# A change to a kernel

A Trainium2 kernel in Tile. Each change is traced through the code before it is run; then its result is given, and at the end why.

## The inputs

From the reference program:

~~~python
kernel_name = 'mk_decoder_preln_d1_seqx_r4_e81e9e'
~~~

The reference program's inputs, by name, type and shape:

~~~text
x: float32 [16, 256, 256]
ctx_1024: float32 [16, 256, 256]
L0_attn_W_qkv: float32 [16, 256, 48]
L0_attn_W_out: float32 [16, 16, 256]
L0_xattn_ifgate_w: float32 [16, 768]
L0_xattn_ifgate_b: float32 [16]
L0_xattn_outnorm_w: float32 [256]
L0_ffn_router_w: float32 [256, 8]
L0_ffn_router_b: float32 [8]
L0_ffn_expert_up: float32 [8, 1024, 256]
L0_ffn_expert_down: float32 [8, 256, 1024]
~~~

## The kernel

This version passes the check below. Parts that the changes do not touch are left out, as marked.

~~~python
import math
from contextlib import ExitStack
import numpy as np
import concourse.bass as bass
import concourse.tile as tile
from concourse import mybir
from concourse.bass_utils import run_bass_kernel_spmd
from concourse.masks import make_identity
from concourse._compat import with_exitstack
F32 = mybir.dt.float32
I32 = mybir.dt.int32
SP, PE, ACT = mybir.EngineType.SP, mybir.EngineType.PE, mybir.EngineType.Activation
AF = mybir.ActivationFunctionType
ALU = mybir.AluOpType
AX = mybir.AxisListType
PSUM = bass.MemoryType.PSUM
P = 128
B, S, D = 16, 256, 256
NA, HA = 16, 16
NQ = NA // 4
NX, HX = 8, 32
E, FF = 8, 1024
SC = S // P
DC = D // P
FC = FF // P
GB = 8
UB = 4
TB = 256
HP = 32
PB = 3
UT = UB * SC
EARLY = 2
SUB = TB // P
REGION = B * S
TOKENS = B * S
ROW = D + E + 1
def halves(u):
    return (2 * u * UB * S - E * (P - 1)) // P + 1
HALF = [halves(1)]
PAIR = [(halves(2) - HALF[0] - E) // 2]
PAIR.append((halves(3) - HALF[0] - 2 * PAIR[0] - E) // 2)
PAIR.append((halves(4) - HALF[0] - 2 * sum(PAIR) - E) // 2)
HALF.append((2 * TOKENS + E * (P - 1)) // P - HALF[0] - 2 * sum(PAIR))
FIRST = HALF[0]
SECOND = FIRST + PAIR[0]
THIRD = SECOND + PAIR[1]
NBLK = THIRD + PAIR[2] + HALF[1]
GAP = 12
UPS = 3
AHEAD = 4
CAP = 15.0
LN_EPS = 1e-5
NORM_EPS = 1e-6
BACKEND_EPS = 5e-5
@with_exitstack
def decoder_layer(
    ctx: ExitStack,
# ... lines 58 to 70 left out
):
    nc = tc.nc
    const = ctx.enter_context(tc.tile_pool(name="const", bufs=1))
    xpool = ctx.enter_context(tc.tile_pool(name="x", bufs=1))
    dram = ctx.enter_context(tc.tile_pool(name="dram", bufs=1, space=bass.MemoryType.DRAM))
    nc.scalar.preload_act_table_set("natural_log_exp_and_others")
    xs = []
    for g in range(B // GB):
        xg = xpool.tile([P, GB, SC, ROW], F32, tag=f"x{g}", name=f"x{g}")
        xs.append(xg)
    def load(b):
        nc.sync.dma_start(out=xs[b // GB][:, b % GB, :, :D], in_=x[b].rearrange("(c p) d -> p c d", p=P))
    def xtile(b, c):
        return xs[b // GB][:, b % GB, c, :D]
    ident = const.tile([P, P], F32, name="ident")
    make_identity(nc, ident)
    ones = const.tile([P, P], F32, name="ones")
    nc.gpsimd.memset(ones, 1.0)
    earlier = const.tile([P, P], F32, name="earlier")
    nc.gpsimd.affine_select(
        out=earlier, in_=ones, compare_op=ALU.is_ge, fill=0.0, base=-1, pattern=[[1, P]], channel_multiplier=-1
    )
    mask_a = const.tile([P, SC, P], F32, name="mask_a")
    nc.gpsimd.memset(mask_a, 0.0)
    nc.gpsimd.affine_select(
        out=mask_a, in_=mask_a, compare_op=ALU.is_ge, fill=1e10, base=0,
        pattern=[[0, SC], [-1, P]], channel_multiplier=1,
    )
    gain = const.tile([P, D], F32, name="gain")
    wrout_sb = const.tile([P, DC, E], F32, name="wrout_sb")
    brout_sb = const.tile([P, E], F32, name="brout_sb")
    def counted(shape, pattern, base, by_partition, name):
        i = const.tile(shape, I32, name=f"{name}_i")
        nc.gpsimd.iota(i, pattern=pattern, base=base, channel_multiplier=by_partition)
        f = const.tile(shape, F32, name=name)
        nc.gpsimd.tensor_copy(f, i)
        return f
    regions = counted([P, E], [[REGION, E]], 0, 0, "regions")
    numbers = counted([P, SUB, E], [[P, SUB], [0, E]], 0, 1, "numbers")
# ... lines 110 to 112 left out
    token = counted([P, B * SC], [[P, B * SC]], 0, 1, "token")
    for g in range(B // GB):
        nc.gpsimd.tensor_copy(
            xs[g][:, :, :, D + E].rearrange("p b c -> p (b c)"), token[:, g * GB * SC : (g + 1) * GB * SC]
        )
    table = dram.tile([E * REGION + TB, ROW], F32, tag="table", name="table")
    acc = dram.tile([TOKENS + TB, D], F32, tag="acc", name="acc")
    free = const.tile([P, E], F32, name="free")
    nc.vector.tensor_copy(free, regions)
    given = const.tile([P, E], F32, name="given")
    nc.vector.memset(given, 0.0)
    def statistics(b, mv, rstd):
        for c in range(SC):
            st = lstm.tile([P, 6], F32, tag="st", name="st", bufs=4)
            nc.vector.bn_stats(st, xtile(b, c))
            nc.vector.bn_aggr(mv[:, c, :], st)
        nc.vector.tensor_scalar(rstd, mv[:, :, 1], LN_EPS, None, ALU.add)
        nc.scalar.activation(rstd, rstd, AF.Ln)
        nc.scalar.activation(rstd, rstd, AF.Exp, scale=-0.5)
    def normalized(xn, b, mv, rstd, engine=nc.gpsimd):
        for c in range(SC):
            engine.tensor_scalar(
                xn[:, c, :], xtile(b, c), mv[:, c, 0:1], rstd[:, c : c + 1], ALU.subtract, ALU.mult
            )
    def transposed(pool, src):
        ps = pool.tile([P, DC, S], F32, tag="t", name="ps_t")
        for dc in range(DC):
            for c in range(SC):
                nc.tensor.transpose(ps[:, dc, c * P : (c + 1) * P], src(c, dc), ident)
        return ps
    mixers = ExitStack()
    lstm = mixers.enter_context(tc.tile_pool(name="lstm", bufs=2))
    ps_t = ctx.enter_context(tc.tile_pool(name="ps_t", bufs=2, space=PSUM))
    attention = ExitStack()
    ps_p = attention.enter_context(tc.tile_pool(name="ps_p", bufs=3, space=PSUM))
    singles = []
    def bank(shape, name):
        if singles:
            return singles[0].tile(shape, F32, tag="s", name=name)
        ps = ps_p.tile([P, 2, 512], F32, tag="s", name=name)[:, 0, : math.prod(shape[1:])]
        if len(shape) == 3:
            return ps.rearrange("p (a b) -> p a b", a=shape[1])
        if len(shape) == 4:
            return ps.rearrange("p (a b c) -> p a b c", a=shape[1], b=shape[2])
        return ps
    def four(name):
        if singles:
            tiles = [singles[0].tile([P, 3 * P], F32, tag="s", name=name) for _ in range(4)]
            return tiles, [(slice(h, h + 1), t[:, None, :]) for h, t in enumerate(tiles)]
        pairs_ = [ps_p.tile([P, 2, 512], F32, tag="s", name=name)[:, :, : 3 * P] for _ in range(2)]
        return [p[:, h, :] for p in pairs_ for h in range(2)], [
            (slice(2 * j, 2 * j + 2), p) for j, p in enumerate(pairs_)
        ]
    att = attention.enter_context(tc.tile_pool(name="att", bufs=2, side="right"))
    big = attention.enter_context(tc.tile_pool(name="big", bufs=1, side="right"))
    extra = const.tile([P, 1], F32, name="extra")
    nc.vector.tensor_reduce(extra, ident.rearrange("p (g h) -> p g h", h=HP)[:, :, HA], AX.X, ALU.add)
    ks = []
    for i in range(2):
        kt = big.tile([P, NQ, S], F32, tag=f"kt{i}", name=f"kt{i}")
        nc.vector.tensor_copy(kt.rearrange("p q s -> p (q s)"), extra.to_broadcast([P, NQ * S]))
        ks.append(kt)
    wqk_in = lstm.tile([P, DC, 2 * NA * HA], F32, tag="mb", name="wqk_in")
    wv_sb = big.tile([P, DC, NA * HA], F32, tag="wv_sb", name="wv_sb")
    wout_sb = lstm.tile([P, 2, D], F32, tag="xn", name="wout_sb", bufs=3)
# ... lines 178 to 187 left out
    wqk_sb = big.tile([P, DC, NA, 2, HA], F32, tag="wqk_sb", name="wqk_sb")
# ... lines 189 to 194 left out
    for i in range(2):
        v = big.tile([P, SC, NA, HP], F32, tag=f"v{i}", name=f"v{i}")
# ... lines 197 to 199 left out
    for i in range(2):
        m = big.tile([P, SC, HP], F32, tag=f"mxs{i}", name=f"mxs{i}")
        nc.gpsimd.memset(m, 0.0)
        mxs.append(m)
    wq = const.tile([P, SC, NA], F32, name="wq")
    def output_sums():
        ps = ps_t.tile([P, D], F32, tag="t", name="ps_wsum")
        for c in range(2):
            nc.tensor.matmul(ps, lhsT=ones, rhs=wout_sb[:, c, :], start=c == 0, stop=c == 1)
        own = const.tile([P, P // NA], F32, name="own")
        nc.vector.tensor_reduce(own, ident.rearrange("p (i l) -> p i l", l=NA), AX.X, ALU.add)
        for c in range(SC):
            wsel = big.tile([P, NA, P // NA], F32, tag="wsel", name="wsel")
# ... lines 213 to 216 left out
            nc.vector.tensor_reduce(wq[:, c, :], wsel, AX.X, ALU.add)
    def step(f, *args):
        return lambda: f(*args)
    seq, quads = {}, {}
    def start1(b):
        mv = lstm.tile([P, SC, 2], F32, tag="mv1", name="mv1")
        rstd = lstm.tile([P, SC], F32, tag="rstd1", name="rstd1")
        statistics(b, mv, rstd)
        xn = lstm.tile([P, SC, D], F32, tag="xn", name="xn", bufs=3)
        normalized(xn, b, mv, rstd, nc.gpsimd if b else nc.vector)
        seq[b] = {"xn": xn}
    def turn1(b):
        xn = seq[b]["xn"]
        ps = transposed(ps_t, lambda c, dc: xn[:, c, dc * P : (dc + 1) * P])
        xnt = att.tile([P, DC, S], F32, tag="xnt", name="xnt", bufs=1)
        nc.scalar.copy(xnt, ps)
        seq[b]["xnt"] = xnt
    def project(b, half):
        xnt = seq[b]["xnt"]
        if half == 0:
            seq[b]["qt"] = att.tile([P, NQ, S], F32, tag="qt", name="qt")
        ps = ps_t.tile([P, 2, S], F32, tag="t", name="ps_qk")
# ... lines 239 to 248 left out
        part = slice(2 * half, 2 * half + 2)
# ... lines 250 to 255 left out
    def project_v(b):
        xnt = seq[b]["xnt"]
        ps = ps_t.tile([P, SC, D], F32, tag="t", name="ps_v")
        for c in range(SC):
            for dc in range(DC):
                nc.tensor.matmul(
                    ps[:, c, :], lhsT=xnt[:, dc, c * P : (c + 1) * P], rhs=wv_sb[:, dc, :],
                    start=dc == 0, stop=dc == DC - 1,
                )
        nc.scalar.copy(vs[b % 2][:, :, :, :HA], ps.rearrange("p c (n h) -> p c n h", n=NA))
    def rows(h):
        return slice(HP * h, HP * h + HP)
    def diagonals(p):
        for block in (p[:, :, :P], p[:, :, S:]):
            nc.gpsimd.affine_select(
                out=block, in_=block, compare_op=ALU.is_ge, fill=0.0, base=0,
                pattern=[[0, 4], [1, P]], channel_multiplier=-1,
            )
    def maxima(k):
        b, quad = divmod(k, NQ)
        qt, kt, mx = seq[b]["qt"], ks[b % 2], mxs[k % 2]
        ps = [ps_p.tile([P, 2, 512], F32, tag="s", name="ps_s") for _ in range(2)]
        def channels(h):
            return slice(HP * h, HP * h + HA)
# ... lines 280 to 289 left out
        less = att.tile([P, 4, SC, P], F32, tag="less", name="less", bufs=1)
        off = att.tile([P, 4], F32, tag="off", name="off")
# ... lines 292 to 300 left out
        rowed = att.tile([P, SC, HP], F32, tag="rowed", name="rowed")
# ... lines 302 to 309 left out
    def weights(k):
        b, quad = divmod(k, NQ)
        kt, qt = ks[b % 2], seq[b]["qt"]
        p = att.tile([P, 4, 3 * P], F32, tag="p", name="p", bufs=PB)
        quads[k]["p"] = p
        ps, parts_ = four("ps_st")
        for h in range(4):
            nc.tensor.matmul(
                ps[h][:, :S], lhsT=kt[rows(h), quad, :P], rhs=qt[rows(h), quad, :], start=True, stop=True
            )
        for h in range(4):
            nc.tensor.matmul(
                ps[h][:, S:], lhsT=kt[rows(h), quad, P:], rhs=qt[rows(h), quad, P:], start=True, stop=True
            )
        for part, x_ in parts_:
            nc.scalar.activation(p[:, part, :], x_, AF.Exp, scale=1.0 / math.sqrt(HA))
        diagonals(p)
    def values(k):
        b, quad = divmod(k, NQ)
        p, v = quads[k]["p"], vs[b % 2]
        if quad == 0:
            seq[b]["avt"] = att.tile([P, NQ, S], F32, tag="avt", name="avt", bufs=1)
        pa = ps_t.tile([P, S], F32, tag="t", name="ps_av")
        for h in range(4):
            nc.tensor.matmul(
                pa[rows(h), :], lhsT=v[:, 0, 4 * quad + h, :], rhs=p[:, h, :S], start=True, stop=False,
                tile_position=(0, HP * h), skip_group_check=True,
            )
        for h in range(4):
            nc.tensor.matmul(
                pa[rows(h), P:], lhsT=v[:, 1, 4 * quad + h, :], rhs=p[:, h, S:], start=False, stop=True,
                tile_position=(0, HP * h), skip_group_check=True,
            )
        nc.scalar.copy(seq[b]["avt"][:, quad, :], pa)
        del quads[k]
    def by_token(b):
        avt = seq[b]["avt"]
        for c in range(SC):
            ps = ps_t.tile([P, NA, HP], F32, tag="t", name="ps_o")
# ... lines 349 to 353 left out
            rs = att.tile([P, NA], F32, tag="rs", name="rs")
            nc.vector.reciprocal(rs, ps[:, :, HA])
            nc.vector.tensor_tensor(rs, rs, wq[:, c, :], ALU.mult)
            nc.vector.tensor_tensor(
                avs[b // GB][:, c, :, b % GB, :].rearrange("p h n -> p n h"),
                ps[:, :, :HA], rs[:, :, None].to_broadcast([P, NA, HA]), ALU.mult,
            )
        del seq[b]
    def reorder(g):
        outs = {}
        def gather(c, h0):
            if h0 == 0:
                outs[c] = lstm.tile([P, P, HA], F32, tag="mb", name="o")
            ps = bank([P, P, 4], "ps_r")
            for h in range(4):
                nc.tensor.transpose(
                    ps[:, :, h], avs[g][:, c, h0 + h, :, :].rearrange("p b n -> p (b n)"), ident
                )
            nc.scalar.copy(outs[c][:, :, h0 : h0 + 4], ps)
        def spread(c, i0, sc):
            ps = bank([P, 4, GB, NA], "ps_x")
            for i in range(4):
                nc.tensor.transpose(
                    ps[:, i].rearrange("p b n -> p (b n)"),
                    outs[c][:, (i0 + i) * NA + sc * 8 :, :][:, :8, :].rearrange("p l h -> p (l h)"),
                    ident,
                )
            at = c * 8 + i0
            dst = xs[g][:, :, sc, :D].rearrange("p b (n i) -> p b n i", i=NA)[:, :, :, at : at + 4]
            nc.vector.tensor_tensor(dst, ps.rearrange("p i b n -> p b n i"), dst, ALU.add)
        gathers = [step(gather, c, h0) for c in range(SC) for h0 in range(0, HA, 4)]
        spreads = [step(spread, c, i0, sc) for c in range(SC) for i0 in (0, 4) for sc in range(SC)]
        return gathers, spreads
    wg = lstm.tile([P, 2 * DC, 2, HP], F32, tag="wg", name="wg", bufs=1)
    nc.gpsimd.memset(wg, 0.0)
    wg_in = lstm.tile([P, 3 * DC, 2 * NX], F32, tag="wg_in", name="wg_in", bufs=1)
    nc.sync.dma_start(out=wg_in, in_=wgate)
# ... lines 391 to 394 left out
    bg = lstm.tile([P, 2], F32, tag="bg", name="bg", bufs=1)
    nc.gpsimd.memset(bg, 0.0)
    for j in range(UB):
        nc.sync.dma_start(out=bg[HP * j : HP * j + NX, :], in_=bgate.rearrange("(i n) -> n i", i=2))
    nc.vector.tensor_scalar(bg, bg, 2.0 / CAP, None, ALU.mult)
    less_cap = lstm.tile([P, 1], F32, tag="less_cap", name="less_cap", bufs=1)
    nc.gpsimd.memset(less_cap, -CAP)
    sumcol = lstm.tile([P, HP], F32, tag="sumcol", name="sumcol", bufs=1)
    nc.gpsimd.memset(sumcol, 0.0)
    nc.gpsimd.memset(sumcol[:, :1], 1.0)
    mix, unit = {}, {}
    def load2(b):
        cin = lstm.tile([P, SC, D], F32, tag="cin", name="cin", bufs=UB + 2)
        nc.sync.dma_start(out=cin, in_=cx[b].rearrange("(c p) d -> p c d", p=P))
        mix.setdefault(b, {})["cin"] = cin
    def quick(b):
        return nc.vector if b >= GB else nc.gpsimd
    def start2(b):
        mv = lstm.tile([P, SC, 2], F32, tag="mv2", name="mv2")
        rstd = lstm.tile([P, SC], F32, tag="rstd2", name="rstd2")
        statistics(b, mv, rstd)
        xn = lstm.tile([P, SC, D], F32, tag="xn", name="xn2", bufs=3)
        normalized(xn, b, mv, rstd, quick(b))
        mix.setdefault(b, {})["xn"] = xn
    def turn2(b):
        m = mix[b]
        m["qt"] = lstm.tile([P, DC, S], F32, tag="qt2", name="qt2", bufs=UB + 1)
        m["ct"] = lstm.tile([P, DC, S], F32, tag="ct2", name="ct2", bufs=UB + 1)
        ps = transposed(ps_t, lambda c, dc: m["cin"][:, c, dc * P : (dc + 1) * P])
        nc.vector.tensor_copy(m["ct"], ps)
        ps = transposed(ps_t, lambda c, dc: m["xn"][:, c, dc * P : (dc + 1) * P])
        nc.scalar.copy(m["qt"], ps)
    def gates(u):
        pg = ps_t.tile([P, 2, S], F32, tag="t", name="ps_g")
        for i in range(2):
            for k in range(2 * DC):
                for j in range(UB):
                    m = mix[u * UB + j]
                    nc.tensor.matmul(
                        pg[rows(j), i, :], lhsT=wg[:, k, i, :], rhs=m["qt" if k < DC else "ct"][:, k % DC, :],
                        start=k == 0, stop=k == 2 * DC - 1, tile_position=(0, HP * j), skip_group_check=True,
                    )
        r = lstm.tile([P, 2, S], F32, tag="r", name="r", bufs=1)
# ... lines 438 to 444 left out
        cs = lstm.tile([P, S], F32, tag="cs", name="cs", bufs=1)
        nc.vector.tensor_tensor_scan(cs, ones[:, :1].to_broadcast([P, S]), nl, 0.0, ALU.mult, ALU.add)
        a = lstm.tile([P, S], F32, tag="a", name="a", bufs=1)
        nc.vector.scalar_tensor_tensor(a, r[:, 0, :], -2.0 * CAP, cs, ALU.mult, ALU.add)
        mm = lstm.tile([P, S], F32, tag="mm", name="mm", bufs=1)
        nc.vector.tensor_tensor_scan(mm, a, a, -3.0e38, ALU.max, ALU.max)
        unit[u] = a, cs, mm
    def gates_out(u):
        a, cs, mm = unit[u]
        scratch = dram.tile([UB, NX, S], F32, tag=f"mm{u}", name=f"mm{u}")
        for j in range(UB):
            nc.sync.dma_start(out=scratch[j], in_=mm[HP * j : HP * j + NX, :])
        nc.vector.tensor_tensor(cs, cs, mm, ALU.subtract)
        unit[u] = a, cs, scratch
    def gates_by_token(u):
        a, cs, scratch = unit[u]
        ps = ps_t.tile([P, 2, SC, P], F32, tag="t", name="ps_g2")
        for i, rowed in enumerate((a, cs)):
            for c in range(SC):
                nc.tensor.transpose(ps[:, i, c, :], rowed[:, c * P : (c + 1) * P], ident)
        at = lstm.tile([P, SC, UB, NX], F32, tag="at", name="at")
        em = lstm.tile([P, SC, UB, NX], F32, tag="em", name="em")
        ps = ps.rearrange("p i c (j h) -> p i c j h", h=HP)[:, :, :, :, :NX]
        nc.vector.tensor_copy(at, ps[:, 0])
        nc.scalar.activation(em, ps[:, 1], AF.Exp, bias=less_cap[:, 0:1])
        nc.vector.tensor_scalar(em, em, BACKEND_EPS, None, ALU.add)
        unit[u] = at, em, scratch
    def maxima2(b):
        mb = lstm.tile([P, NX, S], F32, tag="mb", name="mb")
        nc.sync.dma_start(out=mb, in_=unit[b // UB][2][b % UB].partition_broadcast(P))
        mix[b]["mb"] = mb
        mix[b]["d"], mix[b]["ht"] = {}, {}
    def decay(b, dc):
        at, mb = unit[b // UB][0], mix[b]["mb"]
        d = lstm.tile([P, 4, 3 * P], F32, tag="d", name="d", bufs=PB)
        for h in range(4):
            n = 4 * dc + h
            j = b % UB
            nc.scalar.activation(d[:, h, :S], mb[:, n, :], AF.Exp, bias=at[:, 0, j, n : n + 1], scale=-1.0)
            nc.scalar.activation(d[:, h, S:], mb[:, n, P:], AF.Exp, bias=at[:, 1, j, n : n + 1], scale=-1.0)
        diagonals(d)
        mix[b]["d"][dc] = d
    def scores2(b, dc):
        m, d = mix[b], mix[b]["d"][dc]
        ps, parts_ = four("ps_sc")
        for h in range(4):
            nc.tensor.matmul(
                ps[h][:, :S], lhsT=m["ct"][rows(h), dc, :P], rhs=m["qt"][rows(h), dc, :], start=True, stop=True
            )
        for h in range(4):
            nc.tensor.matmul(
                ps[h][:, S:], lhsT=m["ct"][rows(h), dc, P:], rhs=m["qt"][rows(h), dc, P:],
                start=True, stop=True,
            )
        for part, p in parts_:
            nc.vector.scalar_tensor_tensor(
                d[:, part, :], p, 1.0 / math.sqrt(HX), d[:, part, :], ALU.mult, ALU.mult
            )
    def values2(b, dc):
        m = mix[b]
        cin, d = m["cin"], m["d"].pop(dc)
        m["ht"][dc] = lstm.tile([P, 2, S], F32, tag="ht", name="ht", bufs=3)
        ps = ps_t.tile([P, 2, S], F32, tag="t", name="ps_h")
        for i in range(2):
            for c in range(SC):
                for h in range(4):
                    n = 4 * dc + h
                    nc.tensor.matmul(
                        ps[rows(h), i, c * P :],
                        lhsT=cin[:, c, n * HX : (n + 1) * HX] if i == 0 else sumcol,
                        rhs=d[:, h, :S] if c == 0 else d[:, h, S:],
                        start=c == 0, stop=c == SC - 1, tile_position=(0, HP * h), skip_group_check=True,
                    )
        nc.scalar.copy(m["ht"][dc], ps)
    def finish(b):
        m, ht = mix[b], mix[b]["ht"]
        em = unit[b // UB][1]
        pd = ps_t.tile([P, SC, DC, P], F32, tag="t", name="ps_d")
        ps = ps_t.tile([P, SC, DC, P], F32, tag="t", name="ps_hn")
# ... lines 524 to 529 left out
        den = lstm.tile(shape, F32, tag="den", name="den")
# ... lines 531 to 537 left out
        sq = lstm.tile([P, SC * NX, HX], F32, tag="sq", name="sq", bufs=1)
        nc.scalar.activation(sq, flat, AF.Square)
        g = lstm.tile([P, SC * NX], F32, tag="g", name="g")
# ... lines 541 to 554 left out
    def layer3(b):
        u, j = divmod(b, UB)
        if j == 0:
            routed[u] = {
                "mv": lstm.tile([P, UT, 2], F32, tag="mv3", name="mv3"),
                "rstd": lstm.tile([P, UT], F32, tag="rstd3", name="rstd3"),
                "logit": lstm.tile([P, UT, E], F32, tag="logit", name="logit", bufs=1),
            }
        r, part = routed[u], slice(SC * j, SC * j + SC)
# ... lines 564 to 567 left out
        for other in added:
            tc.declare_no_dep(i.ins, other, reason="blocks given out before have none of these tokens")
    def scale3(b):
        u, j = divmod(b, UB)
        r = routed[u]
        for c in range(SC):
            i = SC * j + c
            quick(b).tensor_scalar(
                xtile(b, c), xtile(b, c), r["mv"][:, i, 0:1], r["rstd"][:, i : i + 1], ALU.subtract, ALU.mult
            )
    def turn3(b):
        ps = transposed(ps_t, lambda c, dc: xtile(b, c)[:, dc * P : (dc + 1) * P])
        xt = lstm.tile([P, DC, S], F32, tag="sq", name="xt3", bufs=1)
        nc.scalar.copy(xt, ps)
        routed[b // UB]["xt"] = xt
    def logits(b):
        u, j = divmod(b, UB)
        xt = routed[u]["xt"]
        if j == 0:
            routed[u]["rowed"] = lstm.tile([P, 2, S], F32, tag="r", name="rowed", bufs=1)
        ps = ps_t.tile([P, S], F32, tag="t", name="ps_l")
        part = slice(HP * j, HP * j + E)
# ... lines 590 to 595 left out
    def logits_by_token(u):
        rowed, logit = routed[u]["rowed"], routed[u]["logit"]
        ps = ps_t.tile([P, SC, P], F32, tag="t", name="ps_lt")
        for c in range(SC):
            nc.tensor.transpose(ps[:, c, :], rowed[:, 0, c * P : (c + 1) * P], ident)
        for c in range(SC):
            nc.vector.tensor_tensor(
                logit.rearrange("p (j c) e -> p c j e", c=SC)[:, c],
                ps[:, c, :].rearrange("p (j r) -> p j r", r=HP)[:, :, :E],
                brout_sb[:, None, :].to_broadcast([P, UB, E]), ALU.add,
            )
    def by_tile(t):
        return t[:, :, None].to_broadcast([P, UT, E])
    def by_expert(t):
        return t[:, None, :].to_broadcast([P, UT, E])
    def small(tag, shape=(P, UT, E), bufs=1):
        return lstm.tile(list(shape), F32, tag=tag, name=tag, bufs=bufs)
    def softmax3(u):
        logit = routed[u]["logit"]
        red = small("red", (P, UT))
        nc.vector.tensor_reduce(red, logit, AX.X, ALU.max)
        nc.vector.tensor_tensor(logit, logit, by_tile(red), ALU.subtract)
        nc.scalar.activation(logit, logit, AF.Exp)
    def choose(u):
# ... lines 620 to 625 left out
        chosen = lstm.tile([P, 2, UT, E], F32, tag="chosen", name="chosen", bufs=1)
# ... lines 627 to 647 left out
    def count(u):
        r = routed[u]
        ps = ps_t.tile([P, UT + 1, E], F32, tag="t", name="ps_n")
        for k in range(UT):
            nc.tensor.matmul(
                ps[:, k:UT, :].rearrange("p t e -> p (t e)"), lhsT=ones if k else earlier,
                rhs=r["sel"][:, : UT - k, :].rearrange("p t e -> p (t e)"), start=k == 0, stop=k == UT - 1,
                skip_group_check=True,
            )
        nc.tensor.matmul(ps[:, UT, :], lhsT=ones, rhs=r["number"], start=True, stop=True, skip_group_check=True)
        slot = small("slot")
        nc.vector.tensor_tensor(slot, ps[:, :UT, :], by_expert(free), ALU.add)
        nc.vector.tensor_tensor(free, free, ps[:, UT, :], ALU.add)
        mine = lstm.tile([P, 2, UT, E], F32, tag="mine", name="mine", bufs=1)
# ... lines 662 to 664 left out
        place = lstm.tile([P, 2, UT], I32, tag="place", name="place")
        nc.vector.tensor_copy(place, placef)
        r["place"] = place
    def send(place, row):
        i = nc.gpsimd.indirect_dma_start(
            out=table, out_offset=bass.IndirectOffsetOnAxis(ap=place, axis=0), in_=row, in_offset=None,
            bounds_check=E * REGION - 1, oob_is_err=False,
        )
        for other in sent:
            tc.declare_no_dep(i.ins, other, reason="the slots of any two rows differ")
        for other in fetched:
            tc.declare_no_dep(i.ins, other, reason="blocks given out before have no slot that was still free")
        sent.append(i.ins)
    def send_unit(u, c0, c1):
        g, t0 = divmod(u * UT, GB * SC)
        source = xs[g].rearrange("p b c r -> p (b c) r")
        for i in range(c0, c1):
            for k in range(2):
                send(routed[u]["place"][:, k, i : i + 1], source[:, t0 + i, :])
    plans, blk = {}, {}
    def plan(pool, ids, size, last=False):
        n, name = len(ids), f"p{ids[0]}"
        k = size // P
        def tile_(tag, shape, own=False):
            return pool.tile(list(shape), F32, tag=f"{tag}{name if own else ''}", name=tag, bufs=1)
        def count_over(have, cnt, nt):
            over = tile_("over", (P, E, TOKENS // P))[:, :, :nt]
            nc.vector.tensor_tensor(
                over, cnt[:, :, None].to_broadcast([P, E, nt]),
                thresholds[:, None, :nt].to_broadcast([P, E, nt]), ALU.is_gt,
            )
            nc.vector.tensor_reduce(have, over, AX.X, ALU.add)
# ... lines 697 to 702 left out
        if k > 1:
            nc.vector.tensor_scalar(cnt, have, 0.5 - k, float(P) / k, ALU.add, ALU.mult)
            count_over(have, cnt, TOKENS // size)
        end, begin = tile_("end", (P, E)), tile_("begin", (P, E))
        nc.vector.tensor_tensor_scan(end, ones[:, :1].to_broadcast([P, E]), have, 0.0, ALU.mult, ALU.add)
        nc.vector.tensor_tensor(begin, end, have, ALU.subtract)
        shape = [P, n, E]
        one, tmp = tile_("one", shape, True), tile_("tmp", shape, True)
        at = blocks[:, :n, None].to_broadcast(shape)
        nc.vector.tensor_tensor(one, at, begin[:, None, :].to_broadcast(shape), ALU.is_ge)
        nc.vector.tensor_tensor(tmp, at, end[:, None, :].to_broadcast(shape), ALU.is_lt)
        nc.vector.tensor_tensor(one, one, tmp, ALU.mult)
        origin = tile_("origin", (P, E))
        nc.vector.scalar_tensor_tensor(origin, begin, -float(k), given, ALU.mult, ALU.add)
        nc.vector.scalar_tensor_tensor(origin, origin, float(P), regions, ALU.mult, ALU.add)
        which = tile_("which", (P, 2, n), True)
        nc.vector.tensor_tensor(tmp, one, falling[:, None, :].to_broadcast(shape), ALU.mult)
        nc.vector.tensor_reduce(which[:, 0, :], tmp, AX.X, ALU.add)
# ... lines 721 to 729 left out
        nc.vector.tensor_scalar(which[:, 0, :], which[:, 0, :], -1.0, float(E), ALU.mult, ALU.add)
        nc.vector.tensor_scalar(which[:, 0, :], which[:, 0, :], float(E - 1), None, ALU.min)
        whichi = pool.tile([P, 2, n], I32, tag=f"whichi{name}", name="whichi", bufs=1)
        nc.vector.tensor_copy(whichi, which)
        if not last:
            nc.vector.tensor_scalar(end, end, float(n), None, ALU.min)
            nc.vector.tensor_scalar(begin, begin, float(n), None, ALU.min)
            nc.vector.tensor_tensor(end, end, begin, ALU.subtract)
            nc.vector.scalar_tensor_tensor(given, end, float(k), given, ALU.mult, ALU.add)
        for i, b in enumerate(ids):
            plans[b] = one[:, i : i + 1, :], whichi[:1, :, i : i + 1], len(sent)
            blk[b] = {"n": k}
    def mixing(group, slow):
        b0, b1 = group * GB, (group + 1) * GB
        ready = b0 + UB
        u = b0 // UB
        def pause(n):
            return [None] * (n if slow else 0)
        first = [step(load2, b) for b in range(b0, ready)] + [step(start2, b0)]
        for b in range(b0, ready):
            if b + 1 < ready:
                first.append(step(start2, b + 1))
            first.append(step(turn2, b))
        first += [step(gates, u), None, None] + pause(4) + [step(gates_out, u), step(gates_by_token, u), None]
        first += [step(maxima2, b0)] + pause(2)
        units = [[(b, dc) for b in range(v * UB, (v + 1) * UB) for dc in range(DC)] for v in (u, u + 1)]
        gap = [(None, None)] * (GAP if slow else 0)
        halves = units[0] + gap + units[1]
        n, n0 = len(halves), len(units[0]) + len(gap)
        second = {
            0: [(load2, ready), (start2, ready)],
            1: [(load2, ready + 1), (turn2, ready), (start2, ready + 1)],
            2: [(turn2, ready + 1), (start2, ready + 2)],
            4: [(load2, ready + 2), (turn2, ready + 2), (start2, ready + 3)],
            5: [(load2, ready + 3)],
            6: [(turn2, ready + 3), (gates, u + 1)],
        }
        if slow:
            second = {
                0: [(load2, ready)],
                1: [(load2, ready + 1)],
                4: [(load2, ready + 2)],
                6: [(load2, ready + 3)],
                8: [(start2, ready)],
                9: [(turn2, ready), (start2, ready + 1)],
                10: [(turn2, ready + 1), (start2, ready + 2)],
                11: [(turn2, ready + 2), (start2, ready + 3)],
                12: [(turn2, ready + 3)],
                17: [(gates, u + 1)],
            }
        second[n0 - 1] = [(gates_out, u + 1), (gates_by_token, u + 1)]
        end = [(4, finish), (2, values2)] if slow else [(2, values2), (3, finish)]
        lags = ((1, scores2), *end, (5, layer3), (7, scale3), (8, turn3), (9, logits))
        rest, outgoing, part = [], [], 0
        for i in range(n + 16):
            if i < n and halves[i][0] is not None:
                b, dc = halves[i]
                rest.append(step(decay, b, dc))
                if dc == DC - 1 and b + 1 < b1 and b + 1 != ready:
                    rest.append(step(maxima2, b + 1))
            for lag, f in lags:
                if not 0 <= i - lag < n or halves[i - lag][0] is None:
                    continue
                b, dc = halves[i - lag]
                if f in (scores2, values2):
                    rest.append(step(f, b, dc))
                elif dc == DC - 1:
                    rest.append(step(f, b))
                    if f is logits and (b + 1) % UB == 0:
                        v = b // UB
                        rest += pause(1) + [step(logits_by_token, v), step(softmax3, v)] + pause(1)
                        rest += [step(choose, v)] + pause(2) + [step(count, v)] + pause(1)
                        outgoing = [step(send_unit, v, c, c + 1) for c in range(UT)]
            for _ in range(min(2, len(outgoing))):
                rest.append(outgoing.pop(0))
                if not outgoing:
                    rest += [step(f, *args) for f, *args in plans_of[v]]
                    part = part or len(rest)
            rest += [step(*x) for x in second.get(i, [])]
            if i == n0 - 1:
                rest.append(step(maxima2, ready))
        return first, rest[:part], rest[part:]
    avs = {}
    def attend_next(k):
        b, quad = divmod(k, NQ)
        if k < B * NQ:
            maxima(k)
        if b + 1 < B:
            if quad == 0:
                turn1(b + 1)
            elif quad < NQ - 1:
                project(b + 1, quad - 1)
        if 0 <= k - 2 < B * NQ:
            weights(k - 2)
        if 0 <= k - 4 < B * NQ:
            done, part = divmod(k - 4, NQ)
            if done % GB == 0 and part == 0:
                avs[done // GB] = big.tile([P, SC, HA, GB, NA], F32, tag="av", name="av")
            values(k - 4)
        if b + 1 < B and quad == NQ - 1:
            project_v(b + 1)
        if 0 <= k - 4 < B * NQ and part == NQ - 1:
            by_token(done)
        if quad == NQ - 2 and b + 2 < B:
            start1(b + 2)
# ... lines 835 to 841 left out
    nc.vector.tensor_scalar(gain, gain, 1.0, None, ALU.add)
    k0 = GB * NQ + 4
    last = B * NQ + 4
    def take(steps):
        f = steps.pop(0)
        if f is not None:
            f()
    def take_evenly(steps, done, total):
        while steps and (all_steps - len(steps)) * total < all_steps * done:
            take(steps)
    for k in range(k0):
        attend_next(k)
    tail = NBLK - THIRD
    pairs = [THIRD + (2 * i + 1) * tail // (2 * PAIR[2]) for i in range(PAIR[2])]
    rests = [i for i in range(THIRD, NBLK) if i not in pairs]
    late = []
    plans_of = [
        [(lambda: plan(lstm, list(range(FIRST)), P),)],
        [(lambda: plan(moe, list(range(FIRST, SECOND)), TB),)],
        [(lambda: plan(moe, list(range(SECOND, THIRD)), TB),), (lambda: make_pads(),)],
        [
            (lambda: send_pads(),), (lambda: plan(moe, pairs, TB),), (lambda: plan(moe, rests, P, True),),
            (lambda: make_room(),),
        ],
    ]
    gathers, spreads = reorder(0)
    first, rest, end = mixing(0, False)
    steps, kept = gathers + spreads + first + rest, end
    all_steps = len(steps)
    for k in range(k0, last):
        attend_next(k)
        take_evenly(steps, k + 1 - k0, last - k0 - EARLY)
    gathers, spreads = reorder(1)
    for f in gathers:
        f()
    attention.close()
    singles.append(ctx.enter_context(tc.tile_pool(name="ps_s", bufs=6, space=PSUM)))
    moe = ctx.enter_context(tc.tile_pool(name="moe", bufs=2, side="right", reuse_waits="tile"))
    unused = []
    def make_pads():
        pad = moe.tile([P, SUB, ROW], F32, tag="pad", name="pad", bufs=1)
        unused.append(pad)
        nc.gpsimd.memset(pad, 0.0)
        nc.vector.tensor_scalar(pad[:, :, D + E], numbers[:, :, 0], float(TOKENS), None, ALU.add)
        i = nc.sync.dma_start(out=acc[TOKENS:].rearrange("(c p) d -> p c d", p=P), in_=pad[:, :, :D])
        for other in added:
            tc.declare_no_dep(i.ins, other, reason="full blocks have no unused slots")
        i = nc.sync.dma_start(out=table[E * REGION :].rearrange("(c p) d -> p c d", p=P), in_=pad)
        for other in sent + fetched:
            tc.declare_no_dep(i.ins, other, reason="these rows are behind all regions")
    def send_pads():
        ends = moe.tile([P, E], F32, tag="ends", name="ends", bufs=1)
        nc.vector.tensor_scalar(ends, regions, float(REGION), None, ALU.add)
        padf = moe.tile([P, E], F32, tag="padf", name="padf", bufs=1)
        nc.vector.tensor_tensor(padf, numbers[:, 0, :], free, ALU.add)
        beyond = moe.tile([P, E], F32, tag="beyond", name="beyond", bufs=1)
        nc.vector.tensor_tensor(beyond, padf, ends, ALU.is_ge)
        nc.vector.scalar_tensor_tensor(padf, beyond, 1e6, padf, ALU.mult, ALU.add)
        padi = moe.tile([P, E], I32, tag="padi", name="padi", bufs=1)
        nc.vector.tensor_copy(padi, padf)
        for e in range(E):
            send(padi[:, e : e + 1], unused[0][:, 0, :])
    def load_rows(i):
        n = blk[i]["n"]
        s = nc.values_load(plans[i][1][:, 1], engines=[SP], min_val=0, max_val=E * REGION)
        r = moe.tile([P, SUB, ROW], F32, tag="rows", name="rows")
        f = nc.sync.dma_start(out=r[:, :n], in_=table[bass.ds(s, n * P)].rearrange("(c p) d -> p c d", p=P))
        for other in sent[plans[i][2] :]:
            tc.declare_no_dep(f.ins, other, reason="the block's slots were taken when it was given out")
        fetched.append(f.ins)
        blk[i]["r"] = r
    def load_up(i):
        e = nc.values_load(plans[i][1][:, 0], engines=[SP], min_val=0, max_val=E - 1)
        pool = late[0] if i >= THIRD else moe
        up = pool.tile([P, DC, FF], F32, tag="up", name="up", bufs=UPS if pool is moe else AHEAD + 1)
        nc.sync.dma_start(out=up, in_=wup[bass.ds(e, 1)].rearrange("o p c f -> p (o c) f"))
        blk[i].update(up=up, e=e)
    def load_down(i):
        pool = late[0] if i >= THIRD else moe
        down = pool.tile([P, FC, D], F32, tag="down", name="down")
        nc.sync.dma_start(out=down, in_=wdown[bass.ds(blk[i]["e"], 1)].rearrange("o p c d -> p (o c) d"))
        blk[i]["down"] = down
    def turn_block(i):
        m = blk[i]
        n, r = m["n"], m["r"]
        ps = ps_t.tile([P, DC, n * P], F32, tag="t", name="ps_r")
        for dc in range(DC):
            for c in range(n):
                nc.tensor.transpose(ps[:, dc, c * P : (c + 1) * P], r[:, c, dc * P : (dc + 1) * P], ident)
        xt = moe.tile([P, DC, TB], F32, tag="xt", name="xt")
        nc.vector.tensor_copy(xt[:, :, : n * P], ps)
        w = moe.tile([P, SUB, E], F32, tag="w", name="w", bufs=1)
        nc.vector.tensor_tensor(w[:, :n], r[:, :n, D : D + E], plans[i][0].to_broadcast([P, n, E]), ALU.mult)
        wt = moe.tile([P, SUB], F32, tag="wt", name="wt", bufs=6)
        nc.vector.tensor_reduce(wt[:, :n], w[:, :n], AX.X, ALU.add)
        to = moe.tile([P, SUB], I32, tag="to", name="to", bufs=6)
        nc.vector.tensor_copy(to[:, :n], r[:, :n, D + E])
        h = moe.tile([P, FC * TB], F32, tag="h", name="h")
        m.update(xt=xt, wt=wt, to=to, h=h[:, : FC * n * P].rearrange("p (f t) -> p f t", f=FC))
    def up_part(i, part, direct):
        m = blk[i]
        t = m["n"] * P
        k = 2 * TB // t
        ps = bank([P, k, t], "ps_u")
        for j in range(k):
            f = part * k + j
            for dc in range(DC):
                nc.tensor.matmul(
                    ps[:, j, :], lhsT=m["up"][:, dc, f * P : (f + 1) * P], rhs=m["xt"][:, dc, :t],
                    start=dc == 0, stop=dc == DC - 1,
                )
        h = m["h"][:, part * k : (part + 1) * k, :]
        if direct:
            nc.scalar.activation(h, ps, AF.Gelu)
        else:
            nc.vector.tensor_copy(h, ps)
    def gelu_block(i):
        h = blk[i]["h"].rearrange("p f t -> p (f t)")
        nc.scalar.activation(h, h, AF.Gelu)
    def down_part(i, c):
# ... lines 962 to 967 left out
        y = moe.tile([P, D], F32, tag="y", name="y", bufs=4)
        nc.vector.tensor_scalar(y, ps, m["wt"][:, c : c + 1], None, ALU.mult)
        a = nc.gpsimd.indirect_dma_start(
            out=acc, out_offset=bass.IndirectOffsetOnAxis(ap=m["to"][:, c : c + 1], axis=0),
            in_=y, in_offset=None, bounds_check=TOKENS + TB - 1, oob_is_err=True, compute_op=ALU.add,
        )
        if c:
            tc.declare_no_dep(a.ins, added[-1], reason="the tokens of an expert's slots differ")
        added.append(a.ins)
    def make_room():
        mixers.close()
        late.append(ctx.enter_context(tc.tile_pool(name="late", bufs=AHEAD + 1, reuse_waits="tile")))
    first, rest, end = mixing(1, True)
    start = spreads + first
    begin = []
    while kept or start:
        begin += start[:1] + kept[:1]
        start, kept = start[1:], kept[1:]
    parts = [(0, FIRST - 6, begin), (FIRST - 6, SECOND - 3, rest), (SECOND - 3, THIRD - 3, end)]
    def size(i0, i1):
        return sum(1 if i < FIRST else 2 for i in range(i0, i1))
    with tc.manual_schedule(engines={PE, ACT, SP}):
        for i in range(2):
            load_rows(i)
            load_up(i)
        load_down(0)
        for _ in range(2 * (len(spreads) + 3)):
            take(parts[0][2])
        turn_block(0)
        ups = downs = THIRD
        for i in range(NBLK + 1):
            direct = i >= THIRD - 2
            work = []
            if i + 2 < NBLK:
                load_rows(i + 2)
            if i + 2 >= THIRD:
                while ups < min(i + AHEAD + 1, NBLK):
                    load_up(ups)
                    ups += 1
                while downs < min(i + AHEAD, NBLK):
                    load_down(downs)
                    downs += 1
            if i - 1 >= 0 and not blk[i - 1].get("direct"):
                gelu_block(i - 1)
                if i < THIRD - 2:
                    nc.scalar.preload_act_table_set("natural_log_exp_and_others")
            if i < NBLK:
                blk[i]["direct"] = direct
                work += [step(up_part, i, part, direct) for part in range(2 * blk[i]["n"])]
            if i + 2 < THIRD:
                work.append(step(load_up, i + 2))
            if i + 1 < NBLK:
                work.append(step(turn_block, i + 1))
            if i >= 1:
                work += [step(down_part, i - 1, c) for c in range(blk[i - 1]["n"])]
            i0, i1, steps = next((x for x in parts if x[0] <= i < x[1]), (0, 1, []))
            if i == i0:
                all_steps = len(steps)
            for j, f in enumerate(work):
                f()
                if j:
                    over = size(i0, i) * len(work) + size(i, i + 1) * (j + 1)
                    take_evenly(steps, over, size(i0, i1) * len(work))
            if i + 1 < THIRD:
                load_down(i + 1)
    nc.sync.dma_start(out=out.rearrange("b s d -> (b s) d"), in_=acc[:TOKENS])
# ... lines 1034 to 1036 left out
):
# ... lines 1038 to 1055 left out
    arrays = {f"in_{k}": np.ascontiguousarray(v) for k, v in arrays.items()}
    nc = bacc.Bacc("TRN2", target_bir_lowering=False, num_devices=1)
    args = [
        nc.dram_tensor(k, v.shape, mybir.dt.from_np(v.dtype), kind="ExternalInput").ap() for k, v in arrays.items()
    ]
    args.append(nc.dram_tensor("out_x", (B, S, D), F32, kind="ExternalOutput").ap())
    with tile.TileContext(nc) as tc:
        decoder_layer(tc, *args)
    r = run_bass_kernel_spmd(nc, [arrays], core_ids=[0])
    return r.results[0]["out_x"]
~~~

## The check

Each version is built for the chip and then run in the instruction-level simulator with its race detector on. The run must end, and the outputs must be finite and agree with the reference within bounds. A version can fail by a data race, a semaphore race, a deadlock, NaN or inf, wrong values, a read of memory that it has not written, or a refusal by the build. The simulator fills memory that was never written with NaN and refuses most reads of bytes that still belong to an earlier tile. Tile gives a tile its slot at its first write; tiles of one tag take their slots in the order in which the code first writes them, while other ready work may be reordered; a deadlock over slots is found when the kernel is built.

## Change 1, to the kernel above

~~~diff
--- before.py
+++ after.py
@@ -45,7 +45,7 @@
 SECOND = FIRST + PAIR[0]
 THIRD = SECOND + PAIR[1]
 NBLK = THIRD + PAIR[2] + HALF[1]
-GAP = 12
+GAPS = 8, 12
 UPS = 3
 AHEAD = 4
 CAP = 15.0
@@ -407,14 +407,14 @@
         cin = lstm.tile([P, SC, D], F32, tag="cin", name="cin", bufs=UB + 2)
         nc.sync.dma_start(out=cin, in_=cx[b].rearrange("(c p) d -> p c d", p=P))
         mix.setdefault(b, {})["cin"] = cin
-    def quick(b):
-        return nc.vector if b >= GB else nc.gpsimd
+    def quick(b, first=UB):
+        return nc.vector if b >= first else nc.gpsimd
     def start2(b):
         mv = lstm.tile([P, SC, 2], F32, tag="mv2", name="mv2")
         rstd = lstm.tile([P, SC], F32, tag="rstd2", name="rstd2")
         statistics(b, mv, rstd)
         xn = lstm.tile([P, SC, D], F32, tag="xn", name="xn2", bufs=3)
-        normalized(xn, b, mv, rstd, quick(b))
+        normalized(xn, b, mv, rstd, quick(b, GB))
         mix.setdefault(b, {})["xn"] = xn
     def turn2(b):
         m = mix[b]
@@ -739,33 +739,33 @@
         for i, b in enumerate(ids):
             plans[b] = one[:, i : i + 1, :], whichi[:1, :, i : i + 1], len(sent)
             blk[b] = {"n": k}
-    def mixing(group, slow):
+    def mixing(group):
         b0, b1 = group * GB, (group + 1) * GB
         ready = b0 + UB
         u = b0 // UB
-        def pause(n):
-            return [None] * (n if slow else 0)
         first = [step(load2, b) for b in range(b0, ready)] + [step(start2, b0)]
         for b in range(b0, ready):
             if b + 1 < ready:
                 first.append(step(start2, b + 1))
             first.append(step(turn2, b))
-        first += [step(gates, u), None, None] + pause(4) + [step(gates_out, u), step(gates_by_token, u), None]
-        first += [step(maxima2, b0)] + pause(2)
+        first += [step(gates, u), None, None] + [None] * (4 * group) + [step(gates_out, u), step(gates_by_token, u), None]
+        first += [step(maxima2, b0)] + [None] * (2 * group)
         units = [[(b, dc) for b in range(v * UB, (v + 1) * UB) for dc in range(DC)] for v in (u, u + 1)]
-        gap = [(None, None)] * (GAP if slow else 0)
+        gap = [(None, None)] * GAPS[group]
         halves = units[0] + gap + units[1]
         n, n0 = len(halves), len(units[0]) + len(gap)
-        second = {
-            0: [(load2, ready), (start2, ready)],
-            1: [(load2, ready + 1), (turn2, ready), (start2, ready + 1)],
-            2: [(turn2, ready + 1), (start2, ready + 2)],
-            4: [(load2, ready + 2), (turn2, ready + 2), (start2, ready + 3)],
-            5: [(load2, ready + 3)],
-            6: [(turn2, ready + 3), (gates, u + 1)],
-        }
-        if slow:
-            second = {
+        second = [
+            {
+                0: [(load2, ready), (start2, ready)],
+                1: [(load2, ready + 1), (turn2, ready), (start2, ready + 1)],
+                2: [(turn2, ready + 1), (start2, ready + 2)],
+                4: [(load2, ready + 2), (turn2, ready + 2), (start2, ready + 3)],
+                5: [(load2, ready + 3)],
+                6: [(turn2, ready + 3), (gates, u + 1)],
+                8: [(gates_out, u + 1)],
+                n0 - 1: [(gates_by_token, u + 1), (maxima2, ready)],
+            },
+            {
                 0: [(load2, ready)],
                 1: [(load2, ready + 1)],
                 4: [(load2, ready + 2)],
@@ -776,10 +776,10 @@
                 11: [(turn2, ready + 2), (start2, ready + 3)],
                 12: [(turn2, ready + 3)],
                 17: [(gates, u + 1)],
-            }
-        second[n0 - 1] = [(gates_out, u + 1), (gates_by_token, u + 1)]
-        end = [(4, finish), (2, values2)] if slow else [(2, values2), (3, finish)]
-        lags = ((1, scores2), *end, (5, layer3), (7, scale3), (8, turn3), (9, logits))
+                n0 - 1: [(gates_out, u + 1), (gates_by_token, u + 1), (maxima2, ready)],
+            },
+        ][group]
+        lags = ((1, scores2), (4, finish), (2, values2), (5, layer3), (7, scale3), (8, turn3), (9, logits))
         rest, outgoing, part = [], [], 0
         for i in range(n + 16):
             if i < n and halves[i][0] is not None:
@@ -797,18 +797,19 @@
                     rest.append(step(f, b))
                     if f is logits and (b + 1) % UB == 0:
                         v = b // UB
-                        rest += pause(1) + [step(logits_by_token, v), step(softmax3, v)] + pause(1)
-                        rest += [step(choose, v)] + pause(2) + [step(count, v)] + pause(1)
+                        pause = [None] * min(v, 1)
+                        rest += pause + [step(logits_by_token, v), step(softmax3, v)] + pause
+                        rest += [step(choose, v)] + 2 * pause + [step(count, v)] + pause
                         outgoing = [step(send_unit, v, c, c + 1) for c in range(UT)]
+            if i == n:
+                scored = len(rest)
             for _ in range(min(2, len(outgoing))):
                 rest.append(outgoing.pop(0))
                 if not outgoing:
                     rest += [step(f, *args) for f, *args in plans_of[v]]
                     part = part or len(rest)
             rest += [step(*x) for x in second.get(i, [])]
-            if i == n0 - 1:
-                rest.append(step(maxima2, ready))
-        return first, rest[:part], rest[part:]
+        return first, rest[:part], rest[part:scored], rest[max(part, scored) :]
     avs = {}
     def attend_next(k):
         b, quad = divmod(k, NQ)
@@ -865,8 +866,8 @@
         ],
     ]
     gathers, spreads = reorder(0)
-    first, rest, end = mixing(0, False)
-    steps, kept = gathers + spreads + first + rest, end
+    first, rest, *kept = mixing(0)
+    steps = gathers + spreads + first + rest
     all_steps = len(steps)
     for k in range(k0, last):
         attend_next(k)
@@ -977,13 +978,13 @@
     def make_room():
         mixers.close()
         late.append(ctx.enter_context(tc.tile_pool(name="late", bufs=AHEAD + 1, reuse_waits="tile")))
-    first, rest, end = mixing(1, True)
-    start = spreads + first
-    begin = []
-    while kept or start:
-        begin += start[:1] + kept[:1]
-        start, kept = start[1:], kept[1:]
-    parts = [(0, FIRST - 6, begin), (FIRST - 6, SECOND - 3, rest), (SECOND - 3, THIRD - 3, end)]
+    def together(x, y):
+        at = sorted([((i + 1) / (len(x) + 1), f) for i, f in enumerate(x)] + [((i + 1) / (len(y) + 1), f) for i, f in enumerate(y)], key=lambda t: t[0])
+        return [f for _, f in at]
+    first, rest, *end = mixing(1)
+    n = first.index(None) - 1
+    begin = together(spreads, kept[0]) + together(first[:n], kept[1]) + first[n:]
+    parts = [(0, FIRST - 3, begin), (FIRST - 3, SECOND - 3, rest), (SECOND - 3, THIRD - 3, end[0] + end[1])]
     def size(i0, i1):
         return sum(1 if i < FIRST else 2 for i in range(i0, i1))
     with tc.manual_schedule(engines={PE, ACT, SP}):
@@ -991,7 +992,7 @@
             load_rows(i)
             load_up(i)
         load_down(0)
-        for _ in range(2 * (len(spreads) + 3)):
+        for _ in range(len(spreads) + len(kept[0])):
             take(parts[0][2])
         turn_block(0)
         ups = downs = THIRD
~~~

### Trace

1. The diff, in order.
- `GAP` becomes `GAPS = 8, 12`.
- `quick` gets a threshold: `scale3` uses Vector from b=4, `start2` still from b=8.
- `mixing(group)` gives group 0 a gap of 8. Its `second` moves `gates_out` to 8 and `gates_by_token` plus `maxima2(ready)` to n0-1. `finish` gets lag 4, before `values2` (tags ht, d, mb).
- The step list is cut in three, at `part` and `scored`.
- `kept` is now two lists. `begin` merges them with `spreads` and `first`, and `parts` ends its first range at FIRST-3.
- The prologue takes `len(spreads) + len(kept[0])` steps.

2. Constants. halves(1)=1032//128+1=9, halves(2)=25, halves(3)=41, halves(4)=57. So FIRST=9, PAIR=[4,8,8], SECOND=13, THIRD=21, HALF[1]=71-9-40=22, NBLK=51. The parts are now (0,6), (6,10), (10,18).

3. Are plans ready when blocks load? `load_rows(i + 2)` asks for plans[9] at i=7, and unit 1's plan is in `begin`, which empties by i=5. plans[13] is needed at i=11, and `rest` empties by i=9. plans[21] is needed at i=19, and `end` empties by i=17. Each host-side lookup finds its key.

4. Group 0 by hand. `halves` has idx 0..7 for b=0..3, 8..15 the gap, 16..23 for b=4..7, so n=24 and n0=16. `maxima2(4)` comes at i=15 and `decay(4,0)` at i=16, so the key exists. `gates(1)` at i=6, `gates_out(1)` at i=8 and `gates_by_token(1)` at i=15 keep their order. The single slots a, cs and mm are not asked for again before `gates(2)`, which sits in `first[n:]`, after all of `kept[1]`.

5. Does ht with 3 slots hold at lag 4? In one i, `finish(b)` precedes `values2(b+1,1)`. Live before it are (b,0), (b,1) and (b+1,0), which is three; the fourth first write follows the release. For d, idx i takes the slot of idx i-3, whose `values2` is at i-1. Both are well ordered within the list. qt2 and ct2: `turn2(11)` takes the slot of b=6, and `scores2(6,1)` is in `kept[0]`, earlier. cin has 6 slots: `load2(11)` takes the slot of b=5, also done earlier.

6. Where does the cut `part` fall? `logits(3)` is idx 7, lag 9, so i=16. UT=8 sends at two per i go at i=16, 17, 18, 19, and the plan follows at i=19, setting `part`. Also at i=19 `decay(5,1)` is emitted, and since 6 is below 8 and is not `ready`, `maxima2(6)` follows. So `maxima2(6)` is in `rest[:part]`, while `decay(6,0)` (i=20) and `decay(6,1)` (i=21) are in `kept[0]`. In the old code, with no gap, i=19 was past every decay (n=16), so no mb tile crossed the cut.

7. What stands between? After the attention loop:
`gathers, spreads = reorder(1)` and `for f in gathers: f()`. Each `gather(c, 0)` does `outs[c] = lstm.tile([P, P, HA], F32, tag="mb", name="o")`. `lstm` has bufs=2, and this tag takes the default. First-write order for tag mb is therefore ..., mb(4), mb(5), mb(6), o(0), o(1), then mb(7) in `kept[0]`. o(0) takes the slot of mb(5), last read by `decay(5,1)`, already emitted. o(1) takes the slot of mb(6), whose last reader is `decay(6,1)`, emitted only in the manual region.

8. Could `decay(6,1)` simply run ahead of the copy into o(1)? It is a ScalarE read of mb(6) writing a d tile. d is rotated over PB=3, so idx 21 needs the slot of idx 18, (5,0), read by `values2(5,0)`. That step is at i=20, in `kept[0]`. TensorE is listed in `tc.manual_schedule(engines={PE, ACT, SP})`, so it keeps code order there. The i=20 list is `decay(6,0)`, `scores2(5,1)`, `values2(5,0)`. Hence `scores2(5,1)` must issue first on TensorE.

9. What does `scores2(5,1)` need? By then `singles` is filled, so `four` takes 4 tiles from `ps_s`, 6 banks. With `ps_t` holding 2 of the 8 banks (the Trainium skill's PSUM page gives 8 banks of 2 KiB per partition), those 6 are the very banks of the closed `ps_p` (3 slots of 2 banks). A `ps_s` tile must therefore wait for the `ps_p` tiles lying there. The last such tiles are `ps_r` of `gather(1, h0)`. They are freed by `nc.scalar.copy(outs[c][:, :, h0 : h0 + 4], ps)`, which writes o(1). Four `gather(1, *)` calls go through three slots, so the banks pass to `ps_s` only after copies into o(1).

10. The chain closed: copy into o(1) waits for mb(6)'s release by `decay(6,1)`; that waits for the d slot, freed by `values2(5,0)`; that is behind `scores2(5,1)` on TensorE; that waits for banks freed by the copy into o(1). More bufs elsewhere or early ScalarE issue does not open it. The merge with `spreads` makes no difference: kept has 20 steps here, so `scores2(5,1)` sorts at 2/21, `values2(5,0)` at 3/21, the first spread at 1/9, `decay(6,1)` at 4/21. That first spread also needs a `ps_s` bank.

11. Remaining places. `scale3` on Vector for b=4..7 only swaps the engine, with SBUF operands throughout, legal there. In `together` the sort uses `key=lambda t: t[0]`, so functions are never compared. `first.index(None) - 1` is 12, the gates step, so `first[:12]` is the loads, starts and turns. The left-out lines of `finish`, `layer3` and `plan` are not needed for the chain.

12. Weighing. Data hazards are tracked by Tile, except between the pairs that the kernel's `declare_no_dep` calls name, and no new one shows. The slot cycle over tag mb, tag d and the `ps_p`/`ps_s` banks follows from code order alone and is independent of timing. The forecast is a deadlock, to be found while the kernel is built.

Verdict before the run: it deadlocks (chance of passing: 8 in 100).

### Result

The version deadlocked.

~~~text
DeadlockException: Deadlock detected!
Tile o_5701 (needed by I-5707, InstTensorCopy from kernel.py::372) is waiting for a slot of tag 'mb' of pool 'lstm' (bufs=2); all of that tag's slots are held by mb_5534, o_5676.
Tile ps_r_5720 (needed by I-5721, InstMatmult from kernel.py::369) is waiting for a slot of tag 's' of pool 'ps_p' (bufs=3); all of that tag's slots are held by ps_r_5702, ps_r_5708, ps_r_5714.
If the tiles on a line above must be live at the same time, raise bufs= for their tag or give some of them another tag.
  line 1063, in kernel: with tile.TileContext(nc) as tc:
~~~

## Trying a fix

Steps 6 to 10 found it: `mb_5534` is mb(6), `o_5676` is o(0), `o_5701` is o(1), and the three `ps_r` tiles hold `ps_p` behind its copy. `maxima2(6)` must follow the cut, and its new donor o(0) needs the spreads emitted first.

~~~diff
--- before.py
+++ after.py
@@ -783,9 +783,10 @@
         rest, outgoing, part = [], [], 0
         for i in range(n + 16):
+            ahead = []
             if i < n and halves[i][0] is not None:
                 b, dc = halves[i]
                 rest.append(step(decay, b, dc))
                 if dc == DC - 1 and b + 1 < b1 and b + 1 != ready:
-                    rest.append(step(maxima2, b + 1))
+                    ahead.append(step(maxima2, b + 1))
             for lag, f in lags:
                 if not 0 <= i - lag < n or halves[i - lag][0] is None:
@@ -809,5 +810,5 @@
                     rest += [step(f, *args) for f, *args in plans_of[v]]
                     part = part or len(rest)
-            rest += [step(*x) for x in second.get(i, [])]
+            rest += ahead + [step(*x) for x in second.get(i, [])]
         return first, rest[:part], rest[part:scored], rest[max(part, scored) :]
     avs = {}
@@ -984,5 +985,5 @@
     first, rest, *end = mixing(1)
     n = first.index(None) - 1
-    begin = together(spreads, kept[0]) + together(first[:n], kept[1]) + first[n:]
+    begin = spreads + kept[0] + together(first[:n], kept[1]) + first[n:]
     parts = [(0, FIRST - 3, begin), (FIRST - 3, SECOND - 3, rest), (SECOND - 3, THIRD - 3, end[0] + end[1])]
     def size(i0, i1):
~~~

The order for tag `mb` becomes mb(4), mb(5), o(0), o(1), mb(6), mb(7). Both `o` tiles replace tiles whose decays precede the gathers; both later maxima replace `o` tiles whose spreads now come first. Each maxima load still precedes its decay, and no buffer grows. The remaining risk is a second slot cycle or race in the merge of `first[:n]` with `kept[1]`, where some lines are left out. The printed slot orders there hold, so passing is likelier than not. Chance of passing: 77 in 100.

The patched version passed the check.

The pass confirms that the slot cycle over tag `mb` is gone; the patched version was not run on a chip. The patch cures it and keeps the gap of 8 and the merge of `first[:n]` with `kept[1]`. It takes back the other merge: `spreads` are no longer interleaved with `kept[0]`. Every `maxima2(b + 1)` step inside a unit, in both groups, now follows the lagged steps of its `i` and any sends and plans there, so more moves than the one at the cut. "`maxima2(6)` must follow the cut" holds only while `o` shares tag `mb` and that tag has two slots. The hunks were not tested singly.

## Why change 1 failed

The rule under "The check" decides it together with steps 8 to 10: tiles of one tag are first written in code order, so o(1) comes behind mb(6), and a tile written before the cut and read after it keeps its slot through `reorder(1)` if its last read cannot run ahead, as `decay(6,1)` cannot here. Before the change group 0 had no gap: at i=19, where `part` falls, every decay was already emitted. In the patch, the spreads that free both `o` tiles are emitted before the steps that write and read mb(6) and mb(7).

On a chip. The build stops while the instructions are being ordered, so no program exists and nothing reaches a chip.

The trace in hindsight. The forecast of a deadlock was right. Steps 6 and 7 decided it and hold: the cut at i=19 separates `maxima2(6)` from its decays, and `outs[c]` claims tag `mb` in between. Step 9 holds too in its count of four gathers over three slots. The message names neither the `d` slots nor `scores2`; those links of steps 8 to 10 rest on printed lines. The patched version passed with `maxima2(6)` behind the cut and the spreads first, with no larger bufs.

To carry over. When a step list is cut at a computed point and other work runs between the parts, list the tiles written before the cut and read after it. Check whether the work in between claims slots of the same tag, as `o` and `mb` do here, and whether the tag has enough slots for both.
